# A change to a kernel

A Trainium2 kernel in raw Bass. Each change is traced through the code before it is run; then its result is given, and at the end why.

## The inputs

From the reference program:

~~~python
kernel_name = 'mk_decoder_postln_d1_seqx_r8_16c136'
~~~

The reference program's inputs, by name, type and shape:

~~~text
x: float32 [16, 128, 128]
ctx_1024: float32 [16, 128, 128]
mask_BxS2_bk0: bool [16, 128]
L0_attn_W_in: float32 [128, 384]
L0_attn_b_in: float32 [384]
L0_attn_short_w: float32 [384, 3]
L0_attn_short_b: float32 [384]
L0_attn_inner_w: float32 [128, 4]
L0_attn_inner_b: float32 [128]
L0_attn_W_out: float32 [128, 128]
L0_attn_b_out: float32 [128]
L0_xattn_sa_wq: float32 [128, 1024]
L0_xattn_sa_wk: float32 [128, 1024]
L0_xattn_sa_wv: float32 [128, 1024]
L0_xattn_sa_wo: float32 [1024, 128]
L0_xattn_sa_bo: float32 [128]
L0_xattn_ca_wq: float32 [128, 1024]
L0_xattn_ca_wk: float32 [128, 1024]
L0_xattn_ca_wv: float32 [128, 1024]
L0_xattn_ca_wo: float32 [1024, 128]
L0_xattn_ca_bo: float32 [128]
L0_xattn_ln1_g: float32 [128]
L0_xattn_ln1_b: float32 [128]
L0_xattn_ln2_g: float32 [128]
L0_xattn_ln2_b: float32 [128]
L0_xattn_ln3_g: float32 [128]
L0_xattn_ln3_b: float32 [128]
L0_xattn_fc1_w: float32 [128, 512]
L0_xattn_fc1_b: float32 [512]
L0_xattn_fc2_w: float32 [512, 128]
L0_xattn_fc2_b: float32 [128]
L0_ffn_g_e: float32 [16, 128]
L0_ffn_b_e: float32 [16, 128]
L0_ffn_W1_e: float32 [16, 128, 128]
L0_ffn_b1_e: float32 [16, 128]
L0_ffn_W2_e: float32 [16, 128, 128]
L0_ffn_b2_e: float32 [16, 128]
L0_ffn_g_s: float32 [128]
L0_ffn_b_s: float32 [128]
L0_ffn_W1_s: float32 [128, 128]
L0_ffn_b1_s: float32 [128]
L0_ffn_W2_s: float32 [128, 128]
L0_ffn_b2_s: float32 [128]
~~~

## The kernel

This version passes the check below. Parts that the changes do not touch are left out, as marked.

~~~python
from contextlib import ExitStack
from itertools import count
import numpy as np
import concourse.bass as bass
from concourse import mybir
F32 = mybir.dt.float32
F32R = mybir.dt.float32r
BF16 = mybir.dt.bfloat16
U8 = mybir.dt.uint8
ALU = mybir.AluOpType
ACT = mybir.ActivationFunctionType
NSEQ, L, D = 16, 128, 128
H, DH = 16, 64
INNER = H * DH
FF = 512
NEXP = 16
WEIGHTS = ("sa_wq", "sa_wk", "sa_wv", "ca_wq", "ca_wk", "ca_wv")
EPS = 1e-5
# ... lines 19 to 26 left out
GRP = 4
NGRP = NSEQ // GRP
GCOLS = GRP * L
EQ, QUADRANT = 4, 32
FC2_BANK = 4
HIDDEN_AHEAD = 2
FF_LOADS = 17
def wait(engine, sem, value):
    if value > 0:
        engine.wait_ge(sem, value)
def f32(ap):
    return ap.bitcast(F32)
class Split:
    def __init__(self, hi, lo):
        self.hi, self.lo = hi, lo
def mm_split(nc, out, w, wsel, x, xsel, first=True):
    nc.tensor.matmul(out, w.hi[wsel], x.hi[xsel], start=first, stop=False)
    nc.tensor.matmul(out, w.hi[wsel], x.lo[xsel], start=False, stop=False)
    return nc.tensor.matmul(out, w.lo[wsel], x.hi[xsel], start=False, stop=True)
class Kernel:
    def __init__(self, nc, io):
        self.nc, self.io = nc, io
        self.taken = 0
        self.raw = {}
# ... lines 51 to 59 left out
    def sb(self, ctx, name, shape, dt=F32):
        size = {F32: 4, F32R: 4, BF16: 2, U8: 1}[dt]
        self.taken += -(-size * int(np.prod(shape[1:])) // 32) * 32
        return ctx.enter_context(self.nc.sbuf_tensor(name, shape, dt))
    def split(self, ctx, name, shape):
        return Split(self.sb(ctx, name + "_hi", shape, F32R), self.sb(ctx, name + "_lo", shape, F32R))
    def split_over_raw(self, ctx, name, shape):
        taken = self.taken
        with ExitStack() as before:
            raw = self.sb(before, name + "_raw", shape)
        self.taken = taken
        lo = self.sb(ctx, name + "_lo", shape, F32R)
        return Split(self.sb(ctx, name + "_hi", shape, F32R), lo), raw
    def banks(self, ctx, tag):
        return [ctx.enter_context(self.nc.psum_tensor(f"{tag}_bank{i}", [128, 512], F32)) for i in range(8)]
    def sems(self, ctx, tag, names):
        return [ctx.enter_context(self.nc.semaphore(f"{tag}_{n}")) for n in names.split()]
def allocate(k, ctx):
    sb, split = k.sb, k.split
    k.ident = sb(ctx, "ident", [128, 128])
    k.half_neg = sb(ctx, "half_neg", [128, NSEQ])
    k.rows = {n: sb(ctx, "row_" + n, [128, 128]) for n in
              "sa_bo ca_bo ln1_g ln1_b ln3_b".split()}
    k.x1 = sb(ctx, "x1", [128, NSEQ, 128])
    k.xres = sb(ctx, "xres", [128, NSEQ, 128])
    k.x1T = split(ctx, "x1T", [128, T])
    k.late_banks = k.banks(ctx, "late")
def allocate_attention(k, ctx):
    sb = k.sb
    k.maskb = sb(ctx, "maskb", [128, T], BF16)
    k.weights = {}
    for n in WEIGHTS:
        k.weights[n], k.raw[n] = k.split_over_raw(ctx, n, [128, INNER])
    k.ctxT, k.raw["ctxT"] = k.split_over_raw(ctx, "ctxT", [128, T])
    k.wo_sa = sb(ctx, "wo_sa", [128, H // 2, 128])
def allocate_feed_forward(k, ctx):
    sb = k.sb
    k.wo_ca = sb(ctx, "wo_ca", [128, H // 2, 128])
    k.late_rows = {n: sb(ctx, "row_" + n, [128, 128]) for n in "ln2_g ln2_b fc2_b".split()}
    k.fc1, k.raw["fc1"] = k.split_over_raw(ctx, "fc1", [128, FF])
    k.fc1_b = sb(ctx, "fc1_b", [128, FF // 128])
    k.fc2 = sb(ctx, "fc2", [128, FF // 128, 128])
    k.ln3_g = sb(ctx, "ln3_g", [128, 128])
# ... lines 103 to 109 stand in the diff
def allocate_probabilities(k, ctx):
    k.P = k.sb(ctx, "P", [128, 2, H, 128])
def allocate_start_tiles(k, early):
    sb = k.sb
    k.w_in = sb(early, "w_in", [128, 3 * D])
    k.tap_rows = sb(early, "tap_rows", [128, 3, 3 * D])
    k.w3_raw = sb(early, "w3_raw", [128, 3, 3 * D])
    k.mask_raw = sb(early, "mask_raw", [128, T], U8)
    k.zeros = sb(early, "zeros", [128, 2 * PAIR * 2])
def allocate_mixer_tiles(k, mixer):
    w3 = k.split(mixer, "w3", [128, 3, 3 * D])
    xT = k.split(mixer, "xT", [128, 2, PAIR, L + 2])
# ... lines 122 to 126 left out
    bias = k.sb(mixer, "conv_bias", [128, 3])
# ... lines 128 to 141 left out
    k.mixer_tiles = (w3, xT, w_out, b_out, taps, short_b, b_in, bias, edge, tap_b, inner, inner_b, C, KV, G, yT,
                     R1, N1, stats1, mv1, rstd1, shift1)
def allocate_late(k, ctx):
    k.overlay(ctx, allocate_start_tiles, allocate_probabilities)
    k.V = k.sb(ctx, "V", [128, 2, INNER])
    k.hT = (k.V[:].rearrange("p b (c l) -> p (b c l)", l=128).rearrange("p (c b l) -> p c b l", b=GRP, l=128),
            k.P[:, 0].rearrange("p (c b) l -> p c b l", b=GRP))
    k.fc1_mm, k.h_ok, k.fc2_mm = k.sems(ctx, "late", "fc1_mm h_ok fc2_mm")
# ... lines 150 to 156 stand in the diff
    for n, tile in k.late_rows.items():
        row_broadcast(nc, sp, tile[:], io[n]).then_inc(k.ff_ld, 16)
    for tile, name in ((k.gainT, "g"), (k.shiftT, "b"), (k.b1_raw, "b1")):
        sp.dma_start(tile[:, 0:NEXP], io[name + "_eT"]).then_inc(k.ff_ld, 16)
        sp.dma_start(tile[:, NEXP:], io[name + "_s"].rearrange("(p o) -> p o", o=1)).then_inc(k.ff_ld, 16)
    sp.dma_start(k.w2[:], io["W2_s"]).then_inc(k.ff_ld, 16)
    sp.dma_start(k.bias2[0:NEXP, :], io["b2_e"]).then_inc(k.ff_ld, 16)
    row_broadcast(nc, sp, k.bias2[NEXP:128, :], io["b2_s"]).then_inc(k.ff_ld, 16)
    sp.wait_ge(k.ff_ld, 16 * FF_LOADS)
def row_broadcast(nc, engine, dst, src_row):
    return engine.dma_start(dst, src_row.partition_broadcast(dst.shape[0]))
def hidden(k, pe, g, blocks=range(FF // 128)):
    for c in blocks:
        wait(pe, k.h_ok, 4 * g + c - 3)
        mm_split(k.nc, k.late_banks[c][:], k.fc1, np.s_[:, c * 128:(c + 1) * 128], k.x1T,
                 np.s_[:, g * GCOLS:(g + 1) * GCOLS]).then_inc(k.fc1_mm, 1)
def gelu_hidden(k, act, g):
    for c in range(FF // 128):
        act.wait_ge(k.fc1_mm, 4 * g + c + 1)
        if c == 0:
            wait(act, k.fc2_mm, g - 1)
        k.nc.scalar.activation(k.hT[g % 2][:, c], k.late_banks[c][:].rearrange("p (b l) -> p b l", b=GRP), ACT.Gelu,
                               bias=k.fc1_b[:, c:c + 1]).then_inc(k.h_ok, 1)
def fc2_sum(k, pe, g):
    pe.wait_ge(k.h_ok, 4 * (g + 1))
    for b in range(GRP):
        for c in range(FF // 128):
            last = k.nc.tensor.matmul(k.late_banks[FC2_BANK][:, b * 128:(b + 1) * 128], k.hT[g % 2][:, c, b, :],
                                      k.fc2[:, c, :], start=(c == 0), stop=(c == FF // 128 - 1))
    last.then_inc(k.fc2_mm, 1)
def mixer_and_attentions(k):
    nc, io = k.nc, k.io
    with ExitStack() as ctx:
# ... lines 190 to 196 left out
        R = k.sb(ctx, "at_R", [128, 128])
        N = k.sb(ctx, "at_N", [128, 128])
        X = k.sb(ctx, "at_X", [128, 128])
        stats = k.sb(ctx, "at_stats", [128, 6])
        mv = k.sb(ctx, "at_mv", [128, 2])
        rstd = k.sb(ctx, "at_rstd", [128, 1])
# ... lines 203 to 206 left out
        V, P, banks = k.V, k.P, k.late_banks
        UNIT_BANK, T_BANK, O_BANK, V_BANK, W_BANK = (0, 1), (2, 3), (4, 5), 6, 7
        (u_mm, q_ok, k_ok, s_mm, max_ok, exp_ok, inv_ok, norm_ok, t_mm, pt_ok, pv_mm, ot_ok, v_mm, v_ok,
         o_mm, r_ok, st_ok, mv_ok, rstd_ok, n_ok, gain_ok, x_ok, res_ok, xT_mm, xT_hi,
         xT_lo) = k.sems(ctx, "at", """u_mm q_ok k_ok s_mm max_ok exp_ok inv_ok norm_ok t_mm pt_ok pv_mm ot_ok
             v_mm v_ok o_mm r_ok st_ok mv_ok rstd_ok n_ok gain_ok x_ok res_ok xT_mm xT_hi xT_lo""")
        (ld_win, ld_small, ld_tok, ld_mask, ld_rows, ld_wo, ident0, ident_ok, zeros_ok, pads_ok, consts_ok, w3_ok,
         whi, wlo, tapb_ok, edge_ok, bias_ok, mask_ok, w_hi, w_lo, ctx_hi, ctx_lo, xhi, xlo, c_mm, c_ok, fix_ok,
         kv_ok, g_part, g_ok, y_ok, o1_mm, xb_ok, r1_ok, st1_ok, mv1_ok, rstd1_ok, shift1_ok, n1_ok, xT1_mm,
         x1hi, x1lo, res1_ok) = k.sems(ctx, "mx", """ld_win ld_small ld_tok ld_mask ld_rows ld_wo ident0 ident_ok
# ... lines 217 to 219 left out
        ld_taps, ld_x, ld_xres = (k.sems(ctx, "mx", names) for names in
                                  ("ld_tap0 ld_tap1 ld_tap2", "ld_x0 ld_x1 ld_x2", "ld_xres0 ld_xres1"))
        ld_w = dict(zip(WEIGHTS + ("ctxT",), k.sems(ctx, "mx", " ".join("ld_" + n for n in WEIGHTS + ("ctxT",)))))
# ... lines 223 to 251 left out
        def seqs(m):
            return slice(m * PAIR, (m + 1) * PAIR)
# ... lines 254 to 291 left out
        def _(pe):
# ... lines 293 to 384 left out
            def projection(p, m, c):
# ... lines 386 to 395 left out
                for j in range(3):
                    w = np.s_[:, j, c * D:(c + 1) * D]
                    hi, lo = (part[:, m % 2, :, j:j + L] for part in (xT.hi, xT.lo))
# ... lines 399 to 414 left out
            def x1_transposes(p, m):
# ... lines 416 to 420 left out
                wait(pe, r_ok, p - 2)
                for b in range(PAIR):
                    last = nc.tensor.transpose(banks[X1T_BANK][:, b * 128:(b + 1) * 128], N1[:, b, :], k.ident[:])
# ... lines 424 to 446 left out
            for p in range(ITEMS + 1):
# ... lines 448 to 457 left out
                projection(p, pair_of(p, PROJECT), 0)
                projection(p, pair_of(p, PROJECT - 1), 2)
                unit(p, 3)
                transposes(p - 1, 3)
                projection(p, pair_of(p, PROJECT), 1)
                mixer_output(p, pair_of(p, OUTPUT))
                out_proj(p - 2)
# ... lines 465 to 471 stand in the diff
            x_transpose(ITEMS - 2)
            hidden(k, pe, 1)
            x_transpose(ITEMS - 1)
            pe.wait_ge(ot_ok, 2 * ITEMS)
            fc2_sum(k, pe, 0)
        @block.scalar
        def _(act):
            def exps(n, g):
# ... lines 480 to 482 left out
                for h in range(HQ * g, HQ * g + HQ):
                    last = nc.scalar.activation(P[:, n % 2, h, :], P[:, n % 2, h, :], ACT.Exp, scale=-1.0,
                                                bias=negmax[:, n % 2, h:h + 1], accum_out=total[:, n % 2, h:h + 1])
                last.then_inc(exp_ok, 1)
            def q_out(p, j):
# ... lines 488 to 492 left out
                nc.scalar.activation(q[:, t % 2, u:u + 2, :],
                                     banks[UNIT_BANK[0]][:].rearrange("p (h l) -> p h l", h=2),
                                     ACT.Copy, scale=NEG_SCALE).then_inc(q_ok, 1)
            def v_out(n, half):
# ... lines 497 to 500 left out
                nc.scalar.activation(V[:, n % 2, half * 512:(half + 1) * 512], banks[V_BANK][:],
                                     ACT.Copy).then_inc(v_ok, 1)
            def ot_out(n, o):
# ... lines 504 to 507 left out
                nc.scalar.activation(OT[:, n % 2, 4 * o:4 * o + 4, :],
                                     banks[O_BANK[o]][:].rearrange("p (c l) -> p c l", c=4),
                                     ACT.Copy).then_inc(ot_ok, 1)
            def xT_high(n):
                if not exists(n):
                    return
                act.wait_ge(xT_mm, n + 1)
                nc.scalar.activation(results[att(n)].hi[:, cols(n)], banks[W_BANK][:, 0:128],
                                     ACT.Copy).then_inc(xT_hi, 1)
# ... lines 517 to 523 stand in the diff
                act.wait_ge(ld_x[min(m, 2)], 16)
                wait(act, c_mm, 3 * (m - 1))
                nc.scalar.activation(xT.hi[:, m % 2, :, 2:], xT_raw[:, seqs(m), :], ACT.Copy).then_inc(xhi, 1)
            def projected(m, c):
                if m is None:
                    return
# ... lines 530 to 533 left out
                nc.scalar.activation(C[:, m % 2, c], two(C_BANK[c]), ACT.Identity,
                                     bias=bias[:, c:c + 1]).then_inc(c_ok, 1)
            def mixer_normal(m):
                if m is None:
                    return
                act.wait_ge(shift1_ok, m + 1)
                wait(act, xT1_mm, m)
                wait(act, res1_ok, 2 * m)
                for b in range(PAIR):
                    last = nc.scalar.activation(N1[:, b], R1[:, b], ACT.Identity, bias=shift1[:, b:b + 1],
                                                scale=rstd1[:, b:b + 1])
                last.then_inc(n1_ok, 1)
            def x1_high(m):
# ... lines 547 to 549 left out
                nc.scalar.activation(k.x1T.hi[:, pcols(m)], banks[X1T_BANK][:, 0:PCOLS], ACT.Copy).then_inc(x1hi, 1)
            def weight_high(n):
                act.wait_ge(ld_w[n], 16)
                nc.scalar.activation(k.weights[n].hi[:], k.raw[n][:], ACT.Copy).then_inc(w_hi, 1)
            def context_high(half):
                act.wait_ge(ld_w["ctxT"], 16)
                part = np.s_[:, half * T // 2:(half + 1) * T // 2]
                nc.scalar.activation(k.ctxT.hi[part], k.raw["ctxT"][part], ACT.Copy).then_inc(ctx_hi, 1)
# ... lines 558 to 560 left out
            nc.scalar.activation(xT.hi[:, :, :, 0:2], zero, ACT.Copy).then_inc(pads_ok, 1)
            nc.scalar.activation(xT.lo[:, :, :, 0:2], zero, ACT.Copy).then_inc(pads_ok, 1)
# ... lines 563 to 569 left out
            for c in range(3):
                act.wait_ge(w3_ok, c + 1)
                part = np.s_[:, :, c * D:(c + 1) * D]
                nc.scalar.activation(w3.hi[part], w3_raw[part], ACT.Copy).then_inc(whi, 1)
# ... lines 574 to 632 left out
        def _(vec):
# ... lines 634 to 651 left out
            def k_out(p, j):
# ... lines 653 to 657 left out
                nc.vector.tensor_copy(kk[:, t % 2, u - 1:u + 1, :],
                                      banks[UNIT_BANK[1]][:].rearrange("p (h l) -> p h l", h=2)).then_inc(k_ok, 1)
            def pt_out(n, g):
# ... lines 661 to 664 left out
                nc.vector.tensor_copy(PT[:, HQ * g:HQ * g + HQ, :],
                                      banks[T_BANK[g % 2]][:].rearrange("p (h l) -> p h l", h=HQ)).then_inc(pt_ok, 1)
            def residual(n):
# ... lines 668 to 671 left out
                if att(n):
                    wait(vec, res_ok, n - NSEQ + 1)
                else:
                    wait(vec, res1_ok, 2 * (n // PAIR) + 1)
                nc.vector.tensor_tensor(R[:], banks[W_BANK][:, 0:128], k.xres[:, seq(n), :], ALU.add).then_inc(r_ok, 1)
                vec.wait_ge(r_ok, n + 1)
                nc.vector.bn_stats(stats[:], R[:]).then_inc(st_ok, 1)
                vec.wait_ge(st_ok, 2 * n + 1)
                nc.vector.bn_aggr(mv[:], stats[:]).then_inc(st_ok, 1)
                vec.wait_ge(st_ok, 2 * n + 2)
                nc.vector.tensor_scalar(mv[:, 1:2], mv[:, 1:2], EPS, None, ALU.add).then_inc(mv_ok, 1)
            def normalise(n):
                if not exists(n):
                    return
                vec.wait_ge(rstd_ok, n + 1)
                wait(vec, x_ok, n)
                nc.vector.tensor_scalar(N[:], R[:], mv[:, 0:1], rstd[:, 0:1], ALU.subtract, ALU.mult).then_inc(n_ok, 1)
            def xT_low(n):
                if not exists(n):
                    return
                vec.wait_ge(xT_hi, n + 1)
                out = results[att(n)]
# ... lines 694 to 703 stand in the diff
                vec.wait_ge(xhi, m + 1)
                nc.vector.tensor_tensor(xT.lo[:, m % 2, :, 2:], xT_raw[:, seqs(m), :], f32(xT.hi[:, m % 2, :, 2:]),
                                        ALU.subtract).then_inc(xlo, 1)
            def first_weights():
                vec.wait_ge(ld_win, 16)
                for c in range(3):
                    vec.wait_ge(ld_taps[c], 16)
                    part = np.s_[:, :, c * D:(c + 1) * D]
                    nc.vector.tensor_tensor(w3_raw[part], w_in[:, c * D:(c + 1) * D].unsqueeze(1).to_broadcast([128, 3, D]),
                                            tap_rows[part], ALU.mult).then_inc(w3_ok, 1)
                    vec.wait_ge(whi, c + 1)
                    nc.vector.tensor_tensor(w3.lo[part], w3_raw[part], f32(w3.hi[part]), ALU.subtract).then_inc(wlo, 1)
                    if c == 0:
                        x_low(0)
            def first_biases():
                vec.wait_ge(ld_small, 16 * 5)
                nc.vector.tensor_tensor(tap_b[:], taps[:], b_in[:].unsqueeze(2).to_broadcast([128, 3, 3]),
                                        ALU.mult).then_inc(tapb_ok, 1)
                vec.wait_ge(tapb_ok, 1)
                nc.vector.tensor_scalar(edge[:, :, 1], tap_b[:, :, 0], -1.0, None, ALU.mult).then_inc(edge_ok, 1)
                vec.wait_ge(edge_ok, 1)
                nc.vector.tensor_tensor(edge[:, :, 0], edge[:, :, 1], tap_b[:, :, 1], ALU.subtract).then_inc(edge_ok, 1)
                nc.vector.tensor_tensor(short_b[:], short_b[:], tap_b[:, :, 2], ALU.add).then_inc(tapb_ok, 1)
                vec.wait_ge(edge_ok, 2)
                vec.wait_ge(tapb_ok, 2)
                nc.vector.tensor_tensor(bias[:], short_b[:], edge[:, :, 0], ALU.subtract).then_inc(bias_ok, 1)
            def inner_convolution(m):
# ... lines 731 to 734 left out
                nc.vector.tensor_scalar(G[:], KV[:, :, 3:3 + L], inner[:, 3:4], inner_b[:, 0:1],
                                        ALU.mult, ALU.add).then_inc(g_part, 1)
                for j in range(3):
                    vec.wait_ge(g_part, 3 * m + j + 1)
                    nc.vector.scalar_tensor_tensor(G[:], KV[:, :, j:j + L], inner[:, j:j + 1], G[:],
                                                   ALU.mult, ALU.add).then_inc(g_part if j < 2 else g_ok, 1)
            def mixer_residual(m):
# ... lines 742 to 746 left out
                nc.vector.tensor_tensor(R1[:], two(OUT1_BANK), k.xres[:, seqs(m), :], ALU.add).then_inc(r1_ok, 1)
            def mixer_statistics(m):
# ... lines 749 to 759 left out
                nc.vector.tensor_scalar(mv1[:, :, 1], mv1[:, :, 1], EPS, None, ALU.add).then_inc(mv1_ok, 1)
            def mixer_shift(m):
# ... lines 762 to 764 left out
                nc.vector.scalar_tensor_tensor(shift1[:], mv1[:, :, 0], -1.0, rstd1[:],
                                               ALU.mult, ALU.mult).then_inc(shift1_ok, 1)
            def x1_low(m):
# ... lines 768 to 770 left out
                nc.vector.tensor_tensor(k.x1T.lo[:, pcols(m)], banks[X1T_BANK][:, 0:PCOLS], f32(k.x1T.hi[:, pcols(m)]),
                                        ALU.subtract).then_inc(x1lo, 1)
# ... lines 773 to 850 left out
        def _(pool):
# ... lines 852 to 858 left out
            def inverse_deviation(n):
                if not exists(n):
                    return
                pool.wait_ge(mv_ok, n + 1)
                nc.gpsimd.tensor_tensor(rstd[:], mv[:, 1:2], k.half_neg[:, 0:1], ALU.pow).then_inc(rstd_ok, 1)
# ... lines 864 to 897 left out
            def output_bias(m):
# ... lines 899 to 901 left out
                pool.wait_ge(ld_xres[0 if m < GRP // PAIR else 1], 16)
                nc.gpsimd.tensor_tensor(k.xres[:, seqs(m), :], k.xres[:, seqs(m), :],
                                        b_out[:].unsqueeze(1).to_broadcast([128, PAIR, 128]),
                                        ALU.add).then_inc(xb_ok, 1)
            def mixer_deviation(m):
# ... lines 907 to 909 left out
                nc.gpsimd.tensor_tensor(rstd1[:], mv1[:, :, 1], k.half_neg[:, 0:PAIR], ALU.pow).then_inc(rstd1_ok, 1)
            def mixer_residuals(m):
# ... lines 912 to 916 left out
                for dst, row in ((k.xres, k.rows["sa_bo"]), (k.x1, k.rows["ln3_b"])):
                    nc.gpsimd.tensor_tensor(dst[:, seqs(m), :], N1[:], row[:].unsqueeze(1).to_broadcast([128, PAIR, 128]),
                                            ALU.add).then_inc(res1_ok, 1)
# ... lines 920 to 925 left out
            nc.gpsimd.memset(k.half_neg[:], -0.5).then_inc(consts_ok, 1)
# ... lines 927 to 944 left out
            for p in range(ITEMS + 1):
# ... lines 946 to 951 left out
                inverse_deviation(p - 2)
# ... lines 953 to 957 left out
            inverse_deviation(ITEMS - 1)
            affine(ITEMS - 1)
            next_residual(ITEMS - 1)
def feed_forward(k):
    nc, io = k.nc, k.io
    with ExitStack() as ctx:
        sb = k.sb
        R = sb(ctx, "ffR", [128, 2, GRP, 128])
        N3 = sb(ctx, "N3", [128, 2, GRP, 128])
# ... lines 967 to 985 stand in the diff
        mv_e = sb(ctx, "mv_e", [128, NEXP // EQ, 2])
# ... lines 987 to 1019 stand in the diff
                sp.wait_ge(x4b, g + 1)
                sp.dma_start(io["scratch"].rearrange("b n d -> n b d")[:, seqs(g), :],
                             X4[0:NEXP, seqs(g), :]).then_inc(parked, 16)
            sp.wait_ge(parked, 16 * NGRP)
            sp.wait_ge(zeroed, 3)
            for i in range(EQ):
# ... lines 1026 to 1032 stand in the diff
            for i in range(EQ):
                sp.dma_start(io["out"][:, 0:NEXP].rearrange("b (c i) d -> i b c d", i=EQ)[i],
                             rE[QUADRANT * i:QUADRANT * i + NSEQ]).then_inc(stored, 16)
# ... lines 1036 to 1078 stand in the diff
            def experts_w2():
                pe.wait_ge(ld_w2e, 16)
                pe.wait_ge(e1_g, 1)
                for c in range(NEXP // EQ):
                    for i in range(EQ):
                        last = nc.tensor.matmul(
# ... lines 1085 to 1132 stand in the diff
                vec.wait_ge(link, next(links))
                for b in range(g * GRP, (g + 1) * GRP):
# ... lines 1135 to 1194 stand in the diff
                vec.wait_ge(xe_in, 16 * EQ)
                nc.vector.tensor_tensor(rE[:], quarter(E2_BANK), xE[:], ALU.add).then_inc(re_ok, 1)
                vec.wait_ge(re_ok, 1)
                for c in range(NEXP // EQ):
                    last = nc.vector.bn_stats(stats_e[:, c], rE[:, c])
                last.then_inc(link, 1)
                vec.wait_ge(link, next(links))
                for c in range(NEXP // EQ):
                    last = nc.vector.bn_aggr(mv_e[:, c], stats_e[:, c])
                last.then_inc(link, 1)
                vec.wait_ge(link, next(links))
                nc.vector.tensor_scalar(mv_e[:, :, 1], mv_e[:, :, 1], EPS, None, ALU.add).then_inc(mv_e_ok, 1)
            def experts_output():
                vec.wait_ge(rstd_e_ok, 1)
                for c in range(NEXP // EQ):
# ... lines 1210 to 1219 stand in the diff
        def _(pool):
# ... lines 1221 to 1245 stand in the diff
def build(nc, io):
    k = Kernel(nc, io)
    with ExitStack() as ctx:
        allocate(k, ctx)
        allocate_late(k, ctx)
        k.overlay(ctx, allocate_mixer_tiles, allocate_feed_forward)
        mixer_and_attentions(k)
        feed_forward(k)
def layouts(a):
# ... lines 1255 to 1261 left out
    for n in "W_in short_w inner_w inner_b W_out b_out".split():
# ... lines 1263 to 1266 left out
    for n in "ln1_g ln1_b ln2_g ln2_b ln3_g ln3_b fc1_w fc2_w fc2_b".split():
        tall[n] = a["L0_xattn_" + n]
    for n in "W1_e W2_e b2_e g_s b_s W1_s b1_s W2_s b2_s".split():
        tall[n] = a["L0_ffn_" + n]
    return {n: np.ascontiguousarray(v) for n, v in tall.items()}
def kernel(**inputs):
# ... lines 1273 to 1275 left out
    arrays = layouts({n: np.asarray(v) for n, v in inputs.items()})
    io = {n: nc.dram_tensor("in_" + n, v.shape, mybir.dt.from_np(v.dtype), kind="ExternalInput").ap()
          for n, v in arrays.items()}
    io["scratch"] = nc.dram_tensor("experts_out", (NSEQ, NEXP, D), F32, kind="Internal").ap()
    io["out"] = nc.dram_tensor("out", (NSEQ, L, D), F32, kind="ExternalOutput").ap()
# ... lines 1281 to 1283 left out
~~~

## The check

Each version is built for the chip and then run in the instruction-level simulator with its race detector on. The run must end, and the outputs must be finite and agree with the reference within bounds. A version can fail by a data race, a semaphore race, a deadlock, NaN or inf, wrong values, a read of memory that it has not written, or a refusal by the build. The simulator fills memory that was never written with NaN and refuses most reads of bytes that still belong to an earlier tile.

## Change 1, to the kernel above

~~~diff
--- before.py
+++ after.py
@@ -103,7 +103,7 @@
     k.gainT = sb(ctx, "gainT", [128, NEXP + 1])
     k.shiftT = sb(ctx, "shiftT", [128, NEXP + 1])
     k.b1_raw = sb(ctx, "b1_raw", [128, NEXP + 1])
-    k.w1, k.raw["w1"] = k.split_over_raw(ctx, "w1s", [128, 128])
+    k.w1 = sb(ctx, "w1s", [128, 128])
     k.w2 = sb(ctx, "w2", [128, 128])
     k.bias2 = sb(ctx, "bias2", [128, 128])
     k.ff_ld, k.ff_hi, k.ff_lo = k.sems(ctx, "ffw", "ld hi lo")
@@ -150,7 +150,7 @@
 def load_feed_forward(k, sp):
     nc, io = k.nc, k.io
     sp.dma_start(k.raw["fc1"][:], io["fc1_w"]).then_inc(k.ff_ld, 16)
-    sp.dma_start(k.raw["w1"][:], io["W1_s"]).then_inc(k.ff_ld, 16)
+    sp.dma_start(k.w1[:], io["W1_s"]).then_inc(k.ff_ld, 16)
     sp.dma_start(k.fc1_b[:], io["fc1_bT"]).then_inc(k.ff_ld, 16)
     sp.dma_start(k.fc2[:], io["fc2_w"].rearrange("(c p) n -> p c n", p=128)).then_inc(k.ff_ld, 16)
     row_broadcast(nc, sp, k.ln3_g[:], io["ln3_g"]).then_inc(k.ff_ld, 16)
@@ -465,7 +465,7 @@
                 scores(p + 1)
                 p_v(p - 1)
             x_transpose(ITEMS - 3)
-            pe.wait_ge(k.ff_lo, 2)
+            pe.wait_ge(k.ff_lo, 1)
             pe.wait_ge(pt_ok, 4 * ITEMS)
             hidden(k, pe, 0)
             out_proj(ITEMS - 1)
@@ -517,7 +517,6 @@
             def feed_forward_high():
                 act.wait_ge(k.ff_ld, 16 * FF_LOADS)
                 nc.scalar.activation(k.fc1.hi[:], k.raw["fc1"][:], ACT.Copy).then_inc(k.ff_hi, 1)
-                nc.scalar.activation(k.w1.hi[:], k.raw["w1"][:], ACT.Copy, scale=k.gainT[:, NEXP:]).then_inc(k.ff_hi, 1)
             def x_high(m):
                 if not 0 <= m < NPAIR:
                     return
@@ -694,10 +693,8 @@
                 nc.vector.tensor_tensor(out.lo[:, cols(n)], banks[W_BANK][:, 0:128], f32(out.hi[:, cols(n)]),
                                         ALU.subtract).then_inc(xT_lo, 1)
             def feed_forward_low():
-                vec.wait_ge(k.ff_hi, 2)
+                vec.wait_ge(k.ff_hi, 1)
                 nc.vector.tensor_tensor(k.fc1.lo[:], k.raw["fc1"][:], f32(k.fc1.hi[:]), ALU.subtract).then_inc(k.ff_lo, 1)
-                nc.vector.scalar_tensor_tensor(k.w1.lo[:], k.raw["w1"][:], k.gainT[:, NEXP:], f32(k.w1.hi[:]),
-                                               ALU.mult, ALU.subtract).then_inc(k.ff_lo, 1)
             def x_low(m):
                 if not 0 <= m < NPAIR:
                     return
@@ -967,19 +964,18 @@
         N5 = sb(ctx, "N5", [128, 2, GRP, 128])
         X4 = k.x1
         res = k.xres
-        zT = k.split(ctx, "zT", [128, 2, GRP, 128])
+        zT = sb(ctx, "zT", [128, 2, GRP, 128])
         gT = sb(ctx, "gT", [128, 2, GRP, 128])
-        w1_raw = sb(ctx, "w1_raw_again", [128, 128])
         w1e = sb(ctx, "w1e", [128, NEXP, 128])
         w2e = sb(ctx, "w2e", [128, NEXP, 128])
-        b1 = sb(ctx, "b1", [128, NEXP + 1])
         zE = sb(ctx, "zE", [128, NSEQ, NEXP])
         hE = sb(ctx, "hE", [128, NEXP, QUADRANT])
         hE_in = sb(ctx, "hE_in", [128, NEXP, NSEQ])
         xE = sb(ctx, "xE", [128, NEXP // EQ, 128])
         rE = sb(ctx, "rE", [128, NEXP // EQ, 128])
-        stats = sb(ctx, "ffstats", [128, 4, NSEQ, 6])
-        mv = sb(ctx, "ffmv", [128, 4, NSEQ, 2])
+        stats = sb(ctx, "ffstats", [128, 3, NSEQ, 6])
+        mv = sb(ctx, "ffmv", [128, 3, NSEQ, 2])
+        var = sb(ctx, "ffvar", [128, 4, NSEQ])
         rstd = sb(ctx, "ffrstd", [128, 4, NSEQ])
         shift = sb(ctx, "ffshift", [128, 4, NSEQ])
         stats_e = sb(ctx, "stats_e", [128, NEXP // EQ, 6])
@@ -987,33 +983,23 @@
         rstd_e = sb(ctx, "rstd_e", [128, NEXP // EQ])
         banks = k.late_banks
         ZT_BANK, W1_BANK, W2_BANK = 5, 6, 7
-        B1_BANK, E1_BANK, E2_BANK = W2_BANK, 0, 1
-        (ld_w1e, ld_w2e, r_ok, x4a, x4b, zT_mm, z_hi, z_lo, ze_ok, w1_mm, g_ok, w2_mm, res_ok, b1_mm,
-         b1_ok, w1e_ok, parked, xe_in, e1_mm, e1_b, e1_g, e2_mm, re_ok, link, mv_e_ok, rstd_e_ok, ne_ok, stored,
-         zeroed) = k.sems(ctx, "ff", """ld_w1e ld_w2e r_ok x4a x4b zT_mm z_hi z_lo ze_ok w1_mm g_ok
-            w2_mm res_ok b1_mm b1_ok w1e_ok parked xe_in e1_mm e1_b e1_g e2_mm re_ok link mv_e_ok rstd_e_ok
-            ne_ok stored zeroed""")
-        mvs, rstd_ok, nrm = (k.sems(ctx, "ff", " ".join(f"{n}{i}" for i in range(4)))
-                             for n in ("moments", "rstd", "normal"))
-        shift1_ok, shift2_ok, shift3_ok = k.sems(ctx, "ff", "shift1_ok shift2_ok shift3_ok")
-        shift_ok = {1: shift1_ok, 2: shift2_ok, 3: shift3_ok}
+        E1_BANK, E2_BANK = 0, 1
+        (ld_w1e, ld_w2e, r_ok, x4a, x4b, zT_mm, z_ok, ze_scaled, ze_ok, w1_mm, g_ok, w2_mm, res_ok, parked, xe_in,
+         e1_mm, e1_b, e1_g, e2_mm, re_ok, link, mv_e_ok, rstd_e_ok, ne_ok, stored, zeroed) = k.sems(
+             ctx, "ff", """ld_w1e ld_w2e r_ok x4a x4b zT_mm z_ok ze_scaled ze_ok w1_mm g_ok w2_mm res_ok parked xe_in
+             e1_mm e1_b e1_g e2_mm re_ok link mv_e_ok rstd_e_ok ne_ok stored zeroed""")
+        var_ln3, var_outer, var_out = k.sems(ctx, "ff", "var_ln3 var_outer var_out")
+        rstd_ln3, rstd_outer, rstd_out = k.sems(ctx, "ff", "rstd_ln3 rstd_outer rstd_out")
+        shift_outer, shift_out = k.sems(ctx, "ff", "shift_outer shift_out")
+        gained_ok, x4_ok, z_normal_ok, out_ok = k.sems(ctx, "ff", "gained_ok x4_ok z_normal_ok out_ok")
         block = ctx.enter_context(nc.Block())
+        LN3, OUTER, INNER_NORM, OUT = 0, 1, 2, 3
         def quarter(bank):
             return banks[bank][:].rearrange("p (b d) -> p b d", b=GRP)
         def seqs(g):
             return slice(g * GRP, (g + 1) * GRP)
-        def ticks(stages):
-            for tick in range(NGRP + 10):
-                for stage, behind in stages:
-                    if 0 <= tick - behind < NGRP:
-                        stage(tick - behind)
-        def first(step):
-            return lambda g: step() if g == 0 else None
-        def last_group(step):
-            return lambda g: step() if g == NGRP - 1 else None
         @block.sync
         def _(sp):
-            sp.dma_start(w1_raw[:], io["W1_s"]).then_inc(ld_w1e, 16)
             sp.dma_start(w1e[:], io["W1_e"].rearrange("n d h -> d n h")).then_inc(ld_w1e, 16)
             sp.dma_start(w2e[:], io["W2_e"].rearrange("n d h -> d n h")).then_inc(ld_w2e, 16)
             for g in range(NGRP):
@@ -1026,7 +1012,7 @@
                 sp.dma_start(xE[QUADRANT * i:QUADRANT * i + NSEQ],
                              io["scratch"].rearrange("b (c i) d -> i b c d", i=EQ)[i]).then_inc(xe_in, 16)
             for g in range(NGRP):
-                sp.wait_ge(nrm[3], g + 1)
+                sp.wait_ge(out_ok, g + 1)
                 sp.dma_start(io["out"].rearrange("b p d -> p b d")[NEXP:, seqs(g), :],
                              res[NEXP:, seqs(g), :]).then_inc(stored, 16)
             sp.wait_ge(ne_ok, 1)
@@ -1036,43 +1022,32 @@
             sp.wait_ge(stored, 16 * (NGRP + EQ))
         @block.tensor
         def _(pe):
-            def later_hidden(g):
-                if g >= HIDDEN_AHEAD:
-                    hidden(k, pe, g)
-            def shift_products():
-                pe.wait_ge(ld_w1e, 32)
-                for e in range(NEXP + 1):
-                    w = w1e[:, e, :] if e < NEXP else w1_raw[:]
-                    last = nc.tensor.matmul(banks[B1_BANK][:, e:e + 1], w, k.shiftT[:, e:e + 1], start=True, stop=True)
-                last.then_inc(b1_mm, 1)
-            def later_fc2(g):
-                if g > 0:
-                    pe.wait_ge(r_ok, g)
-                    fc2_sum(k, pe, g)
+            def next_fc2(g):
+                pe.wait_ge(r_ok, g)
+                fc2_sum(k, pe, g)
             def z_transposes(g):
-                pe.wait_ge(nrm[2], g + 1)
-                wait(pe, ze_ok, g)
+                pe.wait_ge(z_normal_ok, g + 1)
+                wait(pe, ze_scaled, g)
+                wait(pe, z_ok, g)
                 for b in range(GRP):
                     last = nc.tensor.transpose(banks[ZT_BANK][:, b * 128:(b + 1) * 128], N5[:, g % 2, b, :],
                                                k.ident[:])
                 last.then_inc(zT_mm, 1)
             def shared_w1(g):
-                pe.wait_ge(z_lo, g + 1)
+                pe.wait_ge(z_ok, g + 1)
                 wait(pe, g_ok, g)
-                mm_split(nc, banks[W1_BANK][:], k.w1, np.s_[:, :], zT, np.s_[:, g % 2]).then_inc(w1_mm, 1)
+                nc.tensor.matmul(banks[W1_BANK][:], k.w1[:], zT[:, g % 2], start=True, stop=True).then_inc(w1_mm, 1)
             def shared_w2(g):
                 pe.wait_ge(g_ok, g + 1)
-                if g == 0:
-                    pe.wait_ge(b1_ok, 1)
                 wait(pe, res_ok, g)
                 for b in range(GRP):
                     last = nc.tensor.matmul(banks[W2_BANK][:, b * 128:(b + 1) * 128], gT[:, g % 2, b, :], k.w2[:],
                                             start=True, stop=True)
                 last.then_inc(w2_mm, 1)
-            def experts_w1():
+            def experts_w1(experts):
                 pe.wait_ge(ze_ok, NGRP)
-                pe.wait_ge(w1e_ok, NEXP // EQ)
-                for e in range(NEXP):
+                pe.wait_ge(ld_w1e, 16)
+                for e in experts:
                     last = nc.tensor.matmul(banks[E1_BANK][:, e * NSEQ:(e + 1) * NSEQ], w1e[:, e, :], zE[:, :, e],
                                             start=True, stop=True)
                 last.then_inc(e1_mm, 1)
@@ -1085,48 +1060,91 @@
                             banks[E2_BANK][QUADRANT * i:QUADRANT * (i + 1), c * 128:(c + 1) * 128],
                             hE[:, c * EQ + i, :], w2e[:, c * EQ + i, :], start=True, stop=True)
                 last.then_inc(e2_mm, 1)
-            ticks([(last_group(experts_w2), 10), (shared_w2, 6), (later_fc2, 1), (later_hidden, 0),
-                   (shared_w1, 5), (z_transposes, 4), (last_group(experts_w1), 5), (first(shift_products), 3)])
+            next_fc2(1)
+            hidden(k, pe, 2)
+            next_fc2(2)
+            z_transposes(0)
+            shared_w1(0)
+            shared_w2(0)
+            hidden(k, pe, 3)
+            z_transposes(1)
+            shared_w1(1)
+            next_fc2(3)
+            shared_w2(1)
+            for g in (2, 3):
+                z_transposes(g)
+                shared_w1(g)
+                if g == 3:
+                    experts_w1(range(0, 3))
+                shared_w2(g)
+            experts_w1(range(3, NEXP))
+            experts_w2()
         @block.scalar
         def _(act):
-            def normal(g, i, dst, src):
-                act.wait_ge(shift_ok[i], g + 1)
+            def z_normal(g):
+                act.wait_ge(shift_outer, g + 1)
+                wait(act, zT_mm, g - 1)
                 for b in range(GRP):
                     s = g * GRP + b
-                    last = nc.scalar.activation(dst[:, b], src[:, b], ACT.Identity, bias=shift[:, i, s:s + 1],
-                                                scale=rstd[:, i, s:s + 1])
-                last.then_inc(nrm[i], 1)
+                    last = nc.scalar.activation(N5[:, g % 2, b], N3[:, g % 2, b], ACT.Identity,
+                                                bias=shift[:, INNER_NORM, s:s + 1], scale=rstd[:, INNER_NORM, s:s + 1])
+                last.then_inc(z_normal_ok, 1)
             def outer_normal(g):
-                normal(g, 1, X4[:, seqs(g)], N3[:, g % 2])
-            def z_normal(g):
-                wait(act, zT_mm, g - 1)
-                normal(g, 2, N5[:, g % 2], X4[:, seqs(g)])
-            def output(g):
-                normal(g, 3, res[:, seqs(g)], res[:, seqs(g)])
-            def later_gelu(g):
-                if g >= HIDDEN_AHEAD:
-                    gelu_hidden(k, act, g)
-            def z_high(g):
+                act.wait_ge(shift_outer, g + 1)
+                for b in range(GRP):
+                    s = g * GRP + b
+                    last = nc.scalar.activation(X4[:, s], N3[:, g % 2, b], ACT.Identity,
+                                                bias=shift[:, OUTER, s:s + 1], scale=rstd[:, OUTER, s:s + 1])
+                last.then_inc(x4_ok, 1)
+            def z_affine(g):
                 act.wait_ge(zT_mm, g + 1)
                 wait(act, w1_mm, g - 1)
-                nc.scalar.activation(zT.hi[:, g % 2], quarter(ZT_BANK), ACT.Copy).then_inc(z_hi, 1)
+                nc.scalar.activation(zT[:, g % 2], quarter(ZT_BANK), ACT.Identity, bias=k.shiftT[:, NEXP:],
+                                     scale=k.gainT[:, NEXP:]).then_inc(z_ok, 1)
             def gelu_shared(g):
                 if g == 0:
                     act.wait_ge(zeroed, 3)
-                    act.wait_ge(b1_ok, 1)
                 act.wait_ge(w1_mm, g + 1)
                 wait(act, w2_mm, g - 1)
                 nc.scalar.activation(gT[:, g % 2, :, NEXP:], quarter(W1_BANK)[:, :, NEXP:], ACT.Gelu,
-                                     bias=b1[:, NEXP:NEXP + 1]).then_inc(g_ok, 1)
+                                     bias=k.b1_raw[:, NEXP:]).then_inc(g_ok, 1)
+            def output(g):
+                act.wait_ge(shift_out, g + 1)
+                for b in range(GRP):
+                    s = g * GRP + b
+                    last = nc.scalar.activation(res[:, s], res[:, s], ACT.Identity, bias=shift[:, OUT, s:s + 1],
+                                                scale=rstd[:, OUT, s:s + 1])
+                last.then_inc(out_ok, 1)
             def gelu_experts():
                 act.wait_ge(e1_b, 1)
                 nc.scalar.activation(hE[:, :, 0:NSEQ], hE_in[:], ACT.Gelu).then_inc(e1_g, 1)
-            ticks([(later_gelu, 0), (z_normal, 3), (last_group(gelu_experts), 5), (output, 8),
-                   (outer_normal, 2), (gelu_shared, 4), (z_high, 3)])
+            gelu_hidden(k, act, 2)
+            z_normal(0)
+            outer_normal(0)
+            z_affine(0)
+            gelu_shared(0)
+            z_normal(1)
+            gelu_hidden(k, act, 3)
+            z_affine(1)
+            outer_normal(1)
+            gelu_shared(1)
+            z_normal(2)
+            z_affine(2)
+            outer_normal(2)
+            gelu_shared(2)
+            output(0)
+            output(1)
+            z_normal(3)
+            z_affine(3)
+            outer_normal(3)
+            gelu_shared(3)
+            output(2)
+            gelu_experts()
+            output(3)
         @block.vector
         def _(vec):
             links = count(1)
-            def statistics(g, i, src):
+            def moments(g, i, src):
                 for b in range(GRP):
                     last = nc.vector.bn_stats(stats[:, i, g * GRP + b], src[:, b])
                 last.then_inc(link, 1)
@@ -1135,60 +1153,70 @@
                     last = nc.vector.bn_aggr(mv[:, i, b], stats[:, i, b])
                 last.then_inc(link, 1)
                 vec.wait_ge(link, next(links))
-                nc.vector.tensor_scalar(mv[:, i, seqs(g), 1], mv[:, i, seqs(g), 1], EPS, None,
-                                        ALU.add).then_inc(mvs[i], 1)
-            def mean_shift(g, i):
-                vec.wait_ge(rstd_ok[i], g + 1)
-                nc.vector.scalar_tensor_tensor(shift[:, i, seqs(g)], mv[:, i, seqs(g), 0], -1.0, rstd[:, i, seqs(g)],
-                                               ALU.mult, ALU.mult).then_inc(shift_ok[i], 1)
             def residual3(g):
                 vec.wait_ge(k.fc2_mm, g + 1)
-                wait(vec, nrm[0], g - 1)
+                wait(vec, gained_ok, g - 1)
                 nc.vector.tensor_tensor(R[:, g % 2], quarter(FC2_BANK), k.xres[:, seqs(g), :],
                                         ALU.add).then_inc(r_ok, 1)
                 vec.wait_ge(r_ok, g + 1)
-                statistics(g, 0, R[:, g % 2])
-            def first_biases():
-                vec.wait_ge(b1_mm, 1)
-                nc.vector.tensor_tensor(b1[:], banks[B1_BANK][:, 0:NEXP + 1], k.b1_raw[:], ALU.add).then_inc(b1_ok, 1)
+                moments(g, 0, R[:, g % 2])
+                nc.vector.tensor_scalar(var[:, LN3, seqs(g)], mv[:, 0, seqs(g), 1], EPS, None,
+                                        ALU.add).then_inc(var_ln3, 1)
             def gained(g):
-                vec.wait_ge(mvs[0], g + 1)
-                wait(vec, nrm[1], g - 1)
+                wait(vec, x4_ok, g - 1)
+                wait(vec, z_normal_ok, g - 1)
                 for b in range(GRP):
                     last = nc.vector.scalar_tensor_tensor(N3[:, g % 2, b], R[:, g % 2, b],
                                                           mv[:, 0, g * GRP + b, 0:1], k.ln3_g[:],
                                                           ALU.subtract, ALU.mult)
-                last.then_inc(nrm[0], 1)
+                last.then_inc(gained_ok, 1)
             def outer_sums(g):
-                vec.wait_ge(nrm[0], g + 1)
-                vec.wait_ge(rstd_ok[0], g + 1)
+                vec.wait_ge(gained_ok, g + 1)
+                vec.wait_ge(rstd_ln3, g + 1)
                 for b in range(GRP):
                     s = g * GRP + b
-                    last = nc.vector.scalar_tensor_tensor(N3[:, g % 2, b], N3[:, g % 2, b], rstd[:, 0, s:s + 1],
+                    last = nc.vector.scalar_tensor_tensor(N3[:, g % 2, b], N3[:, g % 2, b], rstd[:, LN3, s:s + 1],
                                                           k.x1[:, s, :], ALU.mult, ALU.add)
                 last.then_inc(x4a, 1)
                 vec.wait_ge(x4a, g + 1)
-                statistics(g, 1, N3[:, g % 2])
-            def x4_statistics(g):
-                vec.wait_ge(nrm[1], g + 1)
-                statistics(g, 2, X4[:, seqs(g)])
-            def z_low(g):
-                vec.wait_ge(z_hi, g + 1)
-                wait(vec, w1_mm, g - 1)
-                nc.vector.tensor_tensor(zT.lo[:, g % 2], quarter(ZT_BANK), f32(zT.hi[:, g % 2]),
-                                        ALU.subtract).then_inc(z_lo, 1)
-                nc.vector.tensor_copy(zE[:, seqs(g), :], quarter(ZT_BANK)[:, :, 0:NEXP]).then_inc(ze_ok, 1)
-            def output_statistics(g):
+                moments(g, 1, N3[:, g % 2])
+                nc.vector.tensor_scalar(var[:, OUTER, seqs(g)], mv[:, 1, seqs(g), 1], EPS, None,
+                                        ALU.add).then_inc(var_outer, 1)
+                nc.vector.tensor_scalar(var[:, INNER_NORM, seqs(g)], mv[:, 1, seqs(g), 1], 1.0 + EPS, EPS * EPS,
+                                        ALU.mult, ALU.add).then_inc(var_outer, 1)
+            def outer_shift(g):
+                vec.wait_ge(rstd_outer, g + 1)
+                for i in (INNER_NORM, OUTER):
+                    last = nc.vector.scalar_tensor_tensor(shift[:, i, seqs(g)], mv[:, 1, seqs(g), 0], -1.0,
+                                                          rstd[:, i, seqs(g)], ALU.mult, ALU.mult)
+                last.then_inc(shift_outer, 1)
+            def experts_inputs(g):
+                vec.wait_ge(zT_mm, g + 1)
+                out = zE[:, seqs(g), :]
+                nc.vector.tensor_tensor(out, quarter(ZT_BANK)[:, :, 0:NEXP],
+                                        k.gainT[:, 0:NEXP].unsqueeze(1).to_broadcast([128, GRP, NEXP]),
+                                        ALU.mult).then_inc(ze_scaled, 1)
+                vec.wait_ge(ze_scaled, g + 1)
+                nc.vector.tensor_tensor(out, out, k.shiftT[:, 0:NEXP].unsqueeze(1).to_broadcast([128, GRP, NEXP]),
+                                        ALU.add).then_inc(ze_ok, 1)
+            def output_sum(g):
                 vec.wait_ge(w2_mm, g + 1)
                 vec.wait_ge(x4b, g + 1)
                 nc.vector.tensor_tensor(res[:, seqs(g), :], quarter(W2_BANK), X4[:, seqs(g)],
                                         ALU.add).then_inc(res_ok, 1)
+            def output_statistics(g):
                 vec.wait_ge(res_ok, g + 1)
-                statistics(g, 3, res[:, seqs(g)])
+                moments(g, 2, res[:, seqs(g)])
+                nc.vector.tensor_scalar(var[:, OUT, seqs(g)], mv[:, 2, seqs(g), 1], EPS, None,
+                                        ALU.add).then_inc(var_out, 1)
+            def output_shift(g):
+                vec.wait_ge(rstd_out, g + 1)
+                nc.vector.scalar_tensor_tensor(shift[:, OUT, seqs(g)], mv[:, 2, seqs(g), 0], -1.0,
+                                               rstd[:, OUT, seqs(g)], ALU.mult, ALU.mult).then_inc(shift_out, 1)
             def experts_bias():
-                vec.wait_ge(e1_mm, 1)
+                vec.wait_ge(e1_mm, 2)
                 nc.vector.tensor_tensor(hE_in[:], banks[E1_BANK][:, 0:NEXP * NSEQ].rearrange("p (e b) -> p e b", e=NEXP),
-                                        b1[:, 0:NEXP].unsqueeze(2).to_broadcast([128, NEXP, NSEQ]),
+                                        k.b1_raw[:, 0:NEXP].unsqueeze(2).to_broadcast([128, NEXP, NSEQ]),
                                         ALU.add).then_inc(e1_b, 1)
             def experts_sums():
                 vec.wait_ge(e2_mm, 1)
@@ -1210,10 +1238,39 @@
                     last = nc.vector.tensor_scalar(rE[:, c], rE[:, c], mv_e[:, c, 0:1], rstd_e[:, c:c + 1],
                                                    ALU.subtract, ALU.mult)
                 last.then_inc(ne_ok, 1)
-            ticks([(last_group(experts_bias), 4), (first(first_biases), 4), (x4_statistics, 2),
-                   (lambda g: mean_shift(g, 3), 7), (gained, 1), (lambda g: mean_shift(g, 2), 2),
-                   (outer_sums, 1), (z_low, 3), (lambda g: mean_shift(g, 1), 1), (output_statistics, 4),
-                   (residual3, 0)])
+            residual3(0)
+            gained(0)
+            outer_sums(0)
+            residual3(1)
+            outer_shift(0)
+            gained(1)
+            outer_sums(1)
+            experts_inputs(0)
+            residual3(2)
+            outer_shift(1)
+            output_sum(0)
+            output_statistics(0)
+            gained(2)
+            outer_sums(2)
+            experts_inputs(1)
+            output_shift(0)
+            outer_shift(2)
+            residual3(3)
+            output_sum(1)
+            output_statistics(1)
+            gained(3)
+            outer_sums(3)
+            experts_inputs(2)
+            output_shift(1)
+            output_sum(2)
+            outer_shift(3)
+            output_statistics(2)
+            experts_inputs(3)
+            output_shift(2)
+            output_sum(3)
+            output_statistics(3)
+            experts_bias()
+            output_shift(3)
             experts_sums()
             experts_output()
         @block.gpsimd
@@ -1221,25 +1278,40 @@
             nc.gpsimd.memset(gT[:], 0.0).then_inc(zeroed, 1)
             nc.gpsimd.memset(hE[:], 0.0).then_inc(zeroed, 1)
             nc.gpsimd.memset(xE[:], 0.0).then_inc(zeroed, 1)
-            def row(r):
-                return r[:].unsqueeze(1).to_broadcast([128, GRP, 128])
-            def inverse_deviation(g, i):
-                pool.wait_ge(mvs[i], g + 1)
-                nc.gpsimd.tensor_tensor(rstd[:, i, seqs(g)], mv[:, i, seqs(g), 1], k.half_neg[:, 0:GRP],
-                                        ALU.pow).then_inc(rstd_ok[i], 1)
+            def inverse_ln3(g):
+                pool.wait_ge(var_ln3, g + 1)
+                nc.gpsimd.tensor_tensor(rstd[:, LN3, seqs(g)], var[:, LN3, seqs(g)], k.half_neg[:, 0:GRP],
+                                        ALU.pow).then_inc(rstd_ln3, 1)
+            def inverse_outer(g):
+                pool.wait_ge(var_outer, 2 * g + 2)
+                nc.gpsimd.tensor_tensor(rstd[:, OUTER:INNER_NORM + 1, seqs(g)], var[:, OUTER:INNER_NORM + 1, seqs(g)],
+                                        k.half_neg[:, 0:2 * GRP].rearrange("p (i b) -> p i b", i=2),
+                                        ALU.pow).then_inc(rstd_outer, 1)
+            def inverse_out(g):
+                pool.wait_ge(var_out, g + 1)
+                nc.gpsimd.tensor_tensor(rstd[:, OUT, seqs(g)], var[:, OUT, seqs(g)], k.half_neg[:, 0:GRP],
+                                        ALU.pow).then_inc(rstd_out, 1)
             def second_bias(g):
-                pool.wait_ge(nrm[2], g + 1)
-                nc.gpsimd.tensor_tensor(X4[:, seqs(g)], X4[:, seqs(g)], row(k.bias2), ALU.add).then_inc(x4b, 1)
-            def experts_gain(g):
-                if g == 0:
-                    pool.wait_ge(b1_mm, 1)
-                es = slice(g * EQ, (g + 1) * EQ)
-                nc.gpsimd.tensor_tensor(w1e[:, es, :], w1e[:, es, :],
-                                        k.gainT[:, es].unsqueeze(2).to_broadcast([128, EQ, 128]),
-                                        ALU.mult).then_inc(w1e_ok, 1)
-            ticks([(lambda g: inverse_deviation(g, 2), 2), (lambda g: inverse_deviation(g, 1), 1),
-                   (experts_gain, 3), (second_bias, 3), (lambda g: inverse_deviation(g, 0), 0),
-                   (lambda g: inverse_deviation(g, 3), 9)])
+                pool.wait_ge(x4_ok, g + 1)
+                nc.gpsimd.tensor_tensor(X4[:, seqs(g)], X4[:, seqs(g)],
+                                        k.bias2[:].unsqueeze(1).to_broadcast([128, GRP, 128]),
+                                        ALU.add).then_inc(x4b, 1)
+            inverse_ln3(0)
+            inverse_outer(0)
+            inverse_ln3(1)
+            second_bias(0)
+            inverse_outer(1)
+            inverse_ln3(2)
+            inverse_out(0)
+            second_bias(1)
+            inverse_outer(2)
+            inverse_ln3(3)
+            second_bias(2)
+            inverse_out(1)
+            inverse_outer(3)
+            inverse_out(2)
+            second_bias(3)
+            inverse_out(3)
             pool.wait_ge(mv_e_ok, 1)
             nc.gpsimd.tensor_tensor(rstd_e[:], mv_e[:, :, 1], k.half_neg[:, 0:NEXP // EQ],
                                     ALU.pow).then_inc(rstd_e_ok, 1)
~~~

### Trace

1. Hunks in order.
- `k.w1` becomes one fp32 tile, loaded directly; 17 loads on `ff_ld` remain.
- PE waits `ff_lo >= 1`; the `w1.hi` and `w1.lo` instructions go; `ff_hi` wait becomes 1.
- `zT` becomes one fp32 tile; `w1_raw`, `b1` go; `stats`, `mv` shrink to 3 rows; `var` is new.
- `B1_BANK` goes; new semaphores `z_ok`, `ze_scaled`, `var_*`, `rstd_*`, `shift_*`, `gained_ok`, `x4_ok`, `z_normal_ok`, `out_ok`.
- SP: `w1_raw` load goes; stores wait on `out_ok`.
- PE: `z_transposes` waits on `ze_scaled`, `z_ok`; one matmul in `shared_w1`; `experts_w1` split; explicit order.
- ACT: `z_normal` reads `N3`; `z_affine` reads bank 5; explicit order.
- DVE: `moments`, `outer_shift`, `experts_inputs` (reads bank 5); `experts_bias` waits `e1_mm >= 2`.
- Pool: three inverse functions; `second_bias` waits `x4_ok`; `experts_gain` goes.

2. Counts. `ff_hi` and `ff_lo` each get one increment, and both waits ask for 1. `ld_w1e` gets one DMA, 16, and PE waits 16. `e1_mm` gets two increments, after experts 0–2 and 3–15, and DVE waits 2. `var_outer` gets two per group, and `2 * g + 2` gives 2, 4, 6, 8. All agree.

3. Who touches bank 5 (`ZT_BANK`) for group g? PE writes it in `z_transposes`, ending with `last.then_inc(zT_mm, 1)`. Two readers follow.
- ACT `z_affine`: `act.wait_ge(zT_mm, g + 1)`, `wait(act, w1_mm, g - 1)`, then it reads `quarter(ZT_BANK)`, all 128 partitions, 512 columns.
- DVE `experts_inputs`: `vec.wait_ge(zT_mm, g + 1)`, then it reads `quarter(ZT_BANK)[:, :, 0:NEXP]`, all 128 partitions.

In the passing version the DVE reader `z_low` began with `vec.wait_ge(z_hi, g + 1)`, so both of its bank 5 reads came after the ACT read. That wait left with the block. Does another chain order the two reads?

4. Group 0. Before `experts_inputs(0)` DVE has passed these waits: `fc2_mm` 1 and 2, `r_ok`, `link`, `gained_ok`, `rstd_ln3` 1 and 2, `rstd_outer` 1, `x4a`. In `gained(1)` both waits have value 0 and are skipped. `fc2_mm >= 2` comes from `next_fc2(1)`, the first PE step, before any transpose. The Pool increments derive from DVE's own `var_*`. None of these follows `z_ok`. In the other direction, before `z_affine(0)` ACT waits on `fc1_mm`, `fc2_mm`, `shift_outer` 1 and `zT_mm` 1. `shift_outer` 1 comes from `outer_shift(0)`, which DVE issues before `experts_inputs(0)`. Nothing there follows `ze_scaled`. Both readers are released by the same increment, `zT_mm` = 1, and neither is ordered against the other.

5. Is a read against a read a fault? The Trainium skill, "PSUM — Partial Sum Buffer", states that two different engines on one bank and quadrant at once raise `PSUM_COLLISION`. It includes a ScalarE read against a VectorE read, on the same or on disjoint columns, and colliding readers mostly get wrong data. Both reads cover all four quadrants of bank 5, so this is an unordered bank conflict at group 0.

6. Later groups. Before `experts_inputs(1)` DVE runs `output_sum(0)` with `w2_mm >= 1`, which implies `z_ok >= 1` only. `gained(2)` waits `x4_ok >= 1` and `z_normal_ok >= 1`, both before `z_affine(1)`. Group 1 is unordered too. Before `experts_inputs(3)`, `output_sum(2)` gives `w2_mm >= 3`, hence `z_ok >= 3`, while `z_affine(3)` gives 4. The conflict recurs up to the last group.

7. PE overwriting bank 5. `z_transposes(1)` waits `ze_scaled >= 1` and `z_ok >= 1`, the increments of both readers of group 0. At g = 3 it waits 3 and 3. The write side is closed by those two lines.

8. Is there a cycle before the conflict? PE: `next_fc2(1)` needs `r_ok` 1 from `residual3(0)`. `hidden(2)` needs `h_ok` 5 to 8 from the earlier block, whose ACT schedule is left out. `next_fc2(2)` needs `r_ok` 2 and `h_ok` 12, from `residual3(1)` and `gelu_hidden(2)`. `z_transposes(0)` needs `z_normal(0)`, which needs `outer_shift(0)`, issued after `residual3(1)`. All are reachable, so group 0 arrives at bank 5.

9. Cycles later. `z_transposes(1)` needs `z_normal(1)`, hence `outer_shift(1)`, behind `experts_inputs(0)` and `residual3(2)` (`fc2_mm` 3, already issued). `gelu_hidden(3)` needs `fc1_mm` 13–16 and `fc2_mm` 2, both available. `next_fc2(3)` needs `r_ok` 3 and `h_ok` 16. `residual3(3)` precedes `output_sum(1)` on DVE, as `next_fc2(3)` precedes `shared_w2(1)` on PE. `output(0)` needs `shift_out` 1, from `output_shift(0)`, which needs `rstd_out` 1 from `inverse_out(0)`, which Pool issues before `second_bias(1)`. `output(1)` needs `output_shift(1)`, behind `gained(3)` (`x4_ok` 2, `z_normal_ok` 2) and `experts_inputs(2)` (`zT_mm` 3, after `z_normal(2)`). `inverse_out(1)` sits behind `second_bias(2)`, which needs `x4_ok` 3 from `outer_normal(2)`, issued before `output(0)`. `experts_w1` needs `ze_ok` 4; `experts_inputs(3)` needs only `zT_mm` 4. The traced waits form no cycle.

10. SBUF reuse. `gained` lost its `mvs[0]` wait, but `moments` ends with `vec.wait_ge(link, next(links))` after `bn_aggr`, so `mv` is complete. `N3[:, g % 2]` is rewritten after `x4_ok` and `z_normal_ok` reach g − 1, which covers both ACT readers. `zT[:, g % 2]` is rewritten after `w1_mm >= g - 1`. `N5` keeps `wait(act, zT_mm, g - 1)`. `X4` aliases `k.x1`; `outer_normal(g)` waits `shift_outer`, which follows `x4a` of the same group. `var` slices are written once each before Pool reads them.

11. Other banks. Bank 0 in `experts_w1` follows `next_fc2(3)`, which waits `h_ok >= 16`, so the last gelu read is done. Bank 7 loses the `b1` products, so the removed `b1_ok` waits guarded nothing that remains; `wait(pe, res_ok, g)` still guards its reuse.

12. Values. Normalising twice gives (x − μ) divided by sqrt(v + ε) times sqrt(v/(v + ε) + ε), whose product squared is v(1 + ε) + ε², the value written to `var[:, INNER_NORM]`. In the transposed layout, features lie on partitions, so `gainT[:, NEXP:]` and `shiftT[:, NEXP:]` act per feature; with `b1_raw` as bias this equals the folded form. For `zE` the column index is the token, matching expert columns 0–15. The new matmul is fp32 by fp32 with 512 columns, one bank. Each DVE instruction has at most one PSUM input, and Pool touches only SBUF.

13. Weighing. Space shrinks, counts agree, the arithmetic holds and the schedule completes. The one fault is the pair of reads of bank 5 by ACT `z_affine` and DVE `experts_inputs`, unordered from group 0 on because the `z_hi` wait was removed without replacement. The forecast is a PSUM bank conflict reported as a data race at group 0.

Verdict before the run: it fails with a data race (chance of passing: 12 in 100).

### Result

The version failed with a data race.

~~~text
PsumBankConflict: PSUM bank conflict (core 0): DVE READ(late_bank5) and the earlier Activation READ(late_bank5) both use PSUM bank 5, partitions 0-31, and nothing orders them: the earlier instruction is Activation instruction #835 and engine DVE is only synchronized with Activation instructions through #830.
Prior Instruction I-9136 : ACT Activation wait:S[ff_zT_mm]>=1 out=[dt.float32@zT_set:[[1024, 128], [1, 512]]] in=[dt.float32@late_bank5_set:[[512, 128], [1, 512]], dt.float32@shiftT_set+16:[[17, 128], [1, 1]], dt.float32@gainT_set+16:[[17, 128], [1, 1]], 0] func=ActivationFunctionType.Identity  update:S[ff_z_ok]++1
Current Instruction I-9299 : DVE TensorTensor wait:S[ff_zT_mm]>=1 out=[dt.float32@zE_set:[[256, 128], [1, 64]]] in=[dt.float32@late_bank5_set:[[512, 128], [128, 4], [1, 16]], dt.float32@gainT_set:[[17, 128], [0, 4], [1, 16]]] op=AluOpType.mult  update:S[ff_ze_scaled]++1
~~~

## Trying a fix

Step 4 of the trace found this. Activation #835 is `z_affine(0)` and the DVE TensorTensor is the first instruction of `experts_inputs(0)`; both wait only for `ff_zT_mm` 1, and DVE knows Activation through #830. The DVE read needs `z_ok >= g + 1`.

~~~diff
--- before.py
+++ after.py
@@ -1192,4 +1192,5 @@
                 last.then_inc(shift_outer, 1)
             def experts_inputs(g):
+                vec.wait_ge(z_ok, g + 1)
                 vec.wait_ge(zT_mm, g + 1)
                 out = zE[:, seqs(g), :]
~~~

Each `z_affine(g)` increments `z_ok` once, so `g + 1` orders both bank 5 reads in all four groups; PE already waits for both readers before rewriting. The new risk is a cycle. The tightest case, `experts_inputs(3)`, needs ACT past `output(1)` and `z_normal(3)`, whose `output_shift(1)` and `outer_shift(3)` stand earlier on DVE. No cycle follows and no space changes. A second conflict hidden by the early stop remains the smaller risk. Chance of passing: 88 in 100.

The patched version passed the check.

The run confirms that `vec.wait_ge(z_ok, g + 1)` orders the bank 5 reads and that the schedule still completes; the patched version was not run on a chip. It cures the fault. It gives up the overlap of those two reads, and it also holds DVE until ACT has worked through what it issues before `z_affine(g)`. The `zT_mm` wait kept beside it is now redundant, because `z_affine(g)` has that wait itself. The mirror, a `ze_scaled` wait in `z_affine`, is another place and was not run.

## Why change 1 failed

The deciding rule comes from the Trainium skill, "PSUM — Partial Sum Buffer": ScalarE and VectorE may not access one bank and quadrant at once, even if both only read. Before the change `vec.wait_ge(z_hi, g + 1)` in `z_low` kept the reads apart. By that page, overlapping reads of this kind on a chip end in status 1004 and mostly return wrong data to the readers, and near the edge of the overlap wrong data can come even without the error (not run).

The trace in hindsight. The forecast of the failure was right, and by the real cause. Steps 3 to 5 decided it, and they hold. Step 8 rested on the left-out ACT schedule for `h_ok` 5 to 8; the run reaching both reads settles it. The pass of the patched version supports steps 2, 7 and 9 to 12 in the simulator. The same fault in the later groups, step 6, was never shown by a run, because the failing version stopped at group 0; the added wait covers every g.

To carry over. When a change deletes a DVE step that waited on an ACT step reading the same PSUM bank, check what now orders the remaining DVE read of that bank. Two engines that use the same bank and quadrant and wait only on the producer's semaphore can collide even if both only read.
